# A change to a kernel

A Trainium2 kernel in raw Bass. Each change is traced through the code before it is run; then its result is given, and at the end why.

## The inputs

From the reference program:

~~~python
kernel_name = 'mk_macaron_d1_jaxref_r4_6227c6'
_drawn_inputs = setup_inputs
def setup_inputs(seed: int=0):
    np.random.seed(seed)
    _w = jnp.asarray
    def _L0_attn_setup():
        import jax, jax.numpy as jnp
        import numpy as np
        LAMBDA_0 = 1.0
        EPS = 1e-06
        key = jax.random.key(seed)
        ks = jax.random.split(key, 5)
        B, T, D, H = (4, 512, 256, 128)
        x = jax.random.normal(ks[0], (B, T, D), dtype=jnp.float32)
        Wq = jax.random.normal(ks[1], (H, D), dtype=jnp.float32) * D ** (-0.5)
        Wk = jax.random.normal(ks[2], (H, D), dtype=jnp.float32) * D ** (-0.5)
        Wv = jax.random.normal(ks[3], (H, D), dtype=jnp.float32) * D ** (-0.5)
        Wo = jax.random.normal(ks[4], (D, H), dtype=jnp.float32) * H ** (-0.5)
        bq = jnp.zeros((H,), jnp.float32)
        bk = jnp.zeros((H,), jnp.float32)
        bv = jnp.zeros((H,), jnp.float32)
        bo = jnp.zeros((D,), jnp.float32)
        return {'x': x, 'Wq': Wq, 'bq': bq, 'Wk': Wk, 'bk': bk, 'Wv': Wv, 'bv': bv, 'Wo': Wo, 'bo': bo}
    _L0_attn_in = _L0_attn_setup()
    def _L0_ffn_setup():
        import jax, jax.numpy as jnp
        import numpy as np
        EMB = 256
        FF = 4 * EMB
        def _ternary(w):
            scale = jnp.maximum(jnp.mean(jnp.abs(w)), 1e-08)
            w_t = jnp.clip(jnp.round(w / scale), -1.0, 1.0)
            return w + jax.lax.stop_gradient(w_t - w)
        key = jax.random.key(seed)
        kx, k1, k2, kb1, kb2 = jax.random.split(key, 5)
        x = jax.random.normal(kx, (4, 512, EMB), dtype=jnp.float32)
        lim1 = 1.0 / np.sqrt(EMB)
        lim2 = 1.0 / np.sqrt(FF)
        W1 = jax.random.uniform(k1, (FF, EMB), jnp.float32, -lim1, lim1)
        b1 = jax.random.uniform(kb1, (FF,), jnp.float32, -lim1, lim1)
        W2 = jax.random.uniform(k2, (EMB, FF), jnp.float32, -lim2, lim2)
        b2 = jax.random.uniform(kb2, (EMB,), jnp.float32, -lim2, lim2)
        return {'x': x, 'W1': W1, 'b1': b1, 'W2': W2, 'b2': b2}
    _L0_ffn_in = _L0_ffn_setup()
    _d = {'L0_attn_x': _L0_attn_in['x'], 'L0_attn_Wq': _L0_attn_in['Wq'], 'L0_attn_bq': _L0_attn_in['bq'], 'L0_attn_Wk': _L0_attn_in['Wk'], 'L0_attn_bk': _L0_attn_in['bk'], 'L0_attn_Wv': _L0_attn_in['Wv'], 'L0_attn_bv': _L0_attn_in['bv'], 'L0_attn_Wo': _L0_attn_in['Wo'], 'L0_attn_bo': _L0_attn_in['bo'], 'L0_ffn_W1': _L0_ffn_in['W1'], 'L0_ffn_b1': _L0_ffn_in['b1'], 'L0_ffn_W2': _L0_ffn_in['W2'], 'L0_ffn_b2': _L0_ffn_in['b2']}
    _x0 = _d['L0_attn_x']
    _d['L0_attn_x'] = jax.random.normal(jax.random.fold_in(jax.random.key(seed), 1), (8, 1024, 256), dtype=_x0.dtype)
    del _x0
    return _d
def setup_inputs(seed=0):
    import zlib
    import numpy as np
    out = dict(_drawn_inputs(seed))
    spreads = {'L0_attn_bq': (0.0, 0.1),
     'L0_attn_bk': (0.0, 0.1),
     'L0_attn_bv': (0.0, 0.1),
     'L0_attn_bo': (0.0, 2.0)}
    factors = {'L0_ffn_b1': 8.0, 'L0_ffn_b2': 200.0}
    for name, (base, spread) in spreads.items():
        noise = np.random.default_rng([zlib.crc32(name.encode()), seed]).standard_normal(out[name].shape)
        drawn = base * np.exp(spread * noise) if base else spread * noise
        out[name] = jnp.asarray(drawn.astype(out[name].dtype))
    for name, factor in factors.items():
        out[name] = (out[name] * factor).astype(out[name].dtype)
    return out
~~~

## The kernel

This version passes the check below. Parts that the changes do not touch are left out, as marked.

~~~python
from contextlib import ExitStack
from itertools import zip_longest
import concourse.bass as bass
from concourse import mybir
F32 = mybir.dt.float32
F16 = mybir.dt.float16
ALU = mybir.AluOpType
ACT = mybir.ActivationFunctionType
AX_X = mybir.AxisListType.X
P = 128
BATCH, T, D = 8, 1024, 256
H = 128
# ... lines 13 to 20 left out
NP = BATCH * CHUNKS
GROUP = 4
NG = NP // GROUP
# ... lines 24 to 27 left out
W = 32
RW = W // 2
NW = P // W
NQ = NP // 4
# ... lines 32 to 36 left out
class Places:
    def __init__(self, nc, at):
        self.nc, self.at = nc, at
    def __call__(self, name, shape, dt=F32):
        t = self.nc.alloc_sbuf_tensor_at(name, shape, dt, offset=self.at)
# ... lines 42 to 63 left out
class Preparation:
    def __init__(self, nc, ctx, a, c, ps, absw, below, raw, tmp):
        def sem(name):
            return ctx.enter_context(nc.semaphore(name))
# ... lines 68 to 95 left out
    def absolute(self, act, i):
        act.wait_ge(self.w_in[i], 16)
        for half in (slice(0, 1024), slice(1024, 2048)):
# ... lines 99 to 169 left out
def feed_forward_keys(nc, ctx, places, src, dst, m, c, a):
# ... lines 171 to 177 left out
    def sem(what):
        return ctx.enter_context(nc.semaphore(f"ffn1_{what}"))
# ... lines 180 to 339 left out
    def vector(v):
# ... lines 341 to 387 left out
        def units(q):
            rows = slice(q * W, (q + 1) * W)
# ... lines 390 to 584 left out
    def tensor(pe):
        def first_product(n, f):
# ... lines 587 to 591 left out
            elif f >= 3:
# ... lines 593 to 632 left out
    def last_tensor(pe, part):
# ... lines 634 to 637 left out
        elif part == 1:
# ... lines 639 to 642 left out
        elif part == 2:
# ... lines 644 to 647 left out
        elif part == 3:
# ... lines 649 to 651 left out
    def last_scalar(act, part):
# ... lines 653 to 656 left out
        elif part == 1:
# ... lines 658 to 661 left out
        elif part == 2:
            copy_uT(E, act)
            squares(E + 1, act)
        elif part == 3:
# ... lines 666 to 668 left out
    def last_vector(v, pivot):
# ... lines 670 to 672 left out
        elif pivot == 4:
            invert(E, v)
        elif pivot == 7:
            add_bias(E + 1, v)
        elif pivot == 10:
# ... lines 678 to 708 left out
def factorise(nc, ctx, name, m, c, a=None, places=None, keys=None):
    first = a is not None
    e = Names()
    e.early = None
    def sb(what, shape, dt=F32, at="last"):
        if first:
            return places[at](f"{name}_{what}", shape, dt)
        return ctx.enter_context(nc.sbuf_tensor(f"{name}_{what}", shape, dt))
    def psum(what, shape, dt=F32):
        return ctx.enter_context(nc.psum_tensor(f"{name}_{what}", shape, dt))
    def sem(what):
        return ctx.enter_context(nc.semaphore(f"{name}_{what}"))
    R = c.R
    M = R[:].rearrange("l (r b) x -> l r b x", b=2)[:, :, 1]
    prod = sb("rank_one", [P, RW + 1, W], F32, "raw")
    dl = sb("lane_dinv", [P, W])
    Tt = sb("T_turned", [P, RW, 96])
    T_of = Tt[:].rearrange("c r (b l) -> c (r b) l", b=2)
    dT = [sb(f"dinv_turned{r}", [P, W]) for r in range(NW)]
    nd = sb("minus_dinv", [P, NQ])
    Z = sb("panel", [P, NQ, P], F32, "Z")
    if first:
        YD = [sb(f"panel_over_d{k}", [P, NQ, P - W * (k + 1)]) for k in range(NW - 1)]
        Y = [sb(f"panel_done{k}", [P, NQ, P], F32, "Y") for k in range(NW)]
        y_base = [0] * NW
    else:
        panels = sb("panels", [P, 2, NQ * (96 + 64 + 32)])
        at = [0, NQ * 96, NQ * 160, NQ * 192]
        YD, Y = ([panels[:, i, at[k]:at[k + 1]].rearrange("p (n x) -> p n x", n=NQ) for k in range(NW - 1)]
                 for i in range(2))
        y_base = [W * (k + 1) for k in range(NW - 1)]
        ZR = sb("right_side", [P, NQ, P])
        YR = [m.T[:, NQ * k:NQ * (k + 1)] for k in range(NW)]
    works = [psum(f"work{i}", [P, NQ, P]) for i in range(1 if first else 2)]
    if first:
        wqv = sb("wqv", [P, DC, 2, H], F32, "raw")
        bq = sb("bq_column", [P, 1])
        NA = 3
        aT = [sb(f"aT{s}", [P, HC, DC, P], F32, "raw" if s < 2 else "last") for s in range(NA)]
        uT = sb("uT", [P, QV_MAX, HC, P], F32, "u")
        qT = sb("qT", [P, QV_MAX, HC, P], F32, "q")
        v_out = [sb(f"v{s}", [P, HC, H]) for s in range(2)]
        qT_v, uT_v, v_v = (y.rearrange("(g k) i j -> g i k j", k=HC) for y in (m.qT, m.uT, m.v))
        ps_q = psum("ps_q", [P, HC, P])
        ps_v = psum("ps_v", [P, HC, H])
        ps_dots = psum("ps_dots", [P, GROUP, P])
        dots_rows = sb("dots_rows", [NP, P])
    diag_done = sem("diagonal_done")
    lane_reset = sem("lane_reset")
    chain = sem("lane_chain")
    turned = sem("turned")
    taken = sem("diagonal_taken")
# ... lines 761 to 766 stand in the diff
    nd_done = sem("minus_dinv_done")
    stored = sem("stored")
    e.rows_in = [stored] * 4 if first else [sem(f"last_rows_in{q}") for q in range(4)]
    e.stored, e.all_stored = stored, 16 * 8 * NW
    if first:
        w_in = sem("wqv_in")
        a_in = [sem(f"aT_in{s}") for s in range(NA)]
        u_in = sem("uT_in")
        q_made = sem("q_product")
        q_done = sem("q_done")
        v_made = sem("v_product")
        v_done = sem("v_done")
        uq_done = sem("uq_done")
        dots_done = sem("dots_done")
        cleared = sem("T_cleared")
        rows_kept = sem("dots_rows_kept")
        rows_turned = sem("dots_rows_turned")
        q_stored = sem("q_stored")
        v_stored = [sem(f"v_stored{s}") for s in range(2)]
    def block_of(r):
        return slice(W * r, W * r + W)
    def rows_of(q):
        return slice(W * q, W * q + W)
    def y(k, cols):
        return slice(cols.start - y_base[k], cols.stop - y_base[k])
    def yd(k, cols):
        return slice(cols.start - W * (k + 1), cols.stop - W * (k + 1))
    def after(r):
        return slice(W * (r + 1), P)
    def fills_of(r):
        out = []
        if r > 0:
            if first or r < NW - 1:
                out.append("done")
            if not first:
                out.append("done right")
        if r < NW:
            if first or r < NW - 1:
                out.append("panel")
            if not first:
                out.append("panel right")
        return out
    fill_list = [(r, what) for r in range(NW + 1) for what in fills_of(r)]
    fill_number = {key: i for i, key in enumerate(fill_list)}
    turns = [x for r in range(NW + 1) for x in ([(r, "diagonal")] if r < NW else []) + [(r, f) for f in fills_of(r)]]
    turn_number = {key: i for i, key in enumerate(turns)}
    def area(r, what):
        return works[turn_number[r, what] % len(works)]
    def free(eng, r, what):
        before = turns[:max(0, turn_number[r, what] + 1 - len(works))]
        fills = [fill_number[x] for x in before if x[1] != "diagonal"]
        taken_of = [x[0] for x in before if x[1] == "diagonal"]
        if fills:
            eng.wait_ge(emptied, fills[-1] + 1)
        if taken_of:
            eng.wait_ge(taken, taken_of[-1] + 1)
    def emptied_of(eng, r, what):
        if (r, what) in fill_number:
            eng.wait_ge(emptied, fill_number[r, what] + 1)
    def inject_units(i, r, start):
        for b, q in bank_order():
            nc.tensor.matmul(works[i][rows_of(q), 4 * b:4 * b + 4, 0:W], c.ident[:, block_of(r)],
                             c.ident32[:].unsqueeze(1).to_broadcast([P, 4, W]), start=start, stop=False,
                             skip_group_check=True)
    def slot(n):
        return next(n - x[0] for x in QV_OF if n in x)
    def beside(r):
        return zip_longest(fills_of(r), QV_OF[r] if first and r < NW else ())
    def load_u(sp, r):
        if r and QV_OF[r]:
            sp.wait_ge(dots_done, sum(1 for y in QV_OF[:r] if y))
        for n in QV_OF[r]:
            keys.u_stored(sp, n)
            sp.dma_start(uT[:, slot(n)], uT_v[n]).then_inc(u_in, 16)
    def first_loads(sp):
        w_v = a["WqkvT"].rearrange("(c p) n -> p c n", p=P)
        for i in range(2):
            sp.dma_start(wqv[:, :, i], w_v[:, :, 2 * i * H:(2 * i + 1) * H]).then_inc(w_in, 16)
        sp.dma_start(bq[:], a["bqkv"][0:H].rearrange("(p o) -> p o", o=1)).then_inc(w_in, 16)
        for s in range(NA):
            keys.a_stored(sp, s)
            sp.dma_start(aT[s][:], m.aT[s]).then_inc(a_in[s], 16)
    def sync(sp):
        def load(n):
            s = n % NA
            keys.a_stored(sp, n)
            sp.wait_ge(v_made, n - NA + 1)
            sp.dma_start(aT[s][:], m.aT[n]).then_inc(a_in[s], 16)
        def store_q(n):
            sp.wait_ge(q_done, n + 1)
            sp.dma_start(qT_v[n], qT[:, slot(n)]).then_inc(q_stored, 16)
        def store_v(n):
            s = n % 2
            sp.wait_ge(v_done, n + 1)
            sp.dma_start(v_v[n], v_out[s][:]).then_inc(v_stored[s], 16)
        def keep_d(r):
            sp.wait_ge(turned, r + 1)
            for q in range(4):
                sp.dma_start(m.dinv[block_of(r), NQ * q:NQ * (q + 1)], dT[r][rows_of(q), 0:NQ]
# ... lines 866 to 884 stand in the diff
            for g in range(4):
                pairs = slice(NQ * g, NQ * (g + 1))
                sp.dma_start(m.KK[:, pairs], m.qT[pairs].rearrange("n i j -> i n j")).then_inc(stored, 16)
        for r in range(NW + 1):
            if r:
                keep_d(r - 1)
                if first and r < NW:
                    load_u(sp, r)
            if r == NW and e.early is not None:
                e.early(sp)
            if first and r:
                keep_rows(r - 1)
            if not first and r == NW - 1:
                fetch_q()
                for k in range(NW - 1):
                    keep_rows(k)
            if not first and r == NW:
                keep_rows(r - 1)
            if first and r < NW:
                for n in QV_OF[r]:
                    store_q(n)
                    if n + NA < NSTEP:
                        load(n + NA)
                    store_v(n)
                    if n < 2:
                        keys.last_sync(sp, n)
        if first:
            sp.wait_ge(q_stored, 16 * NSTEP)
            for s in range(2):
                sp.wait_ge(v_stored[s], 16 * NSTEP // 2)
        if e.early is None:
# ... lines 916 to 922 stand in the diff
            links[0] += 1
            ins.then_inc(chain, 1)
            return links[0]
        def take(r):
            if first or r:
                v.wait_ge(diag_done, r + 1 if first else r)
            else:
                v.wait_ge(e.first_blocks, e.all_blocks)
            nc.vector.transpose(M[:, 0:RW, 0:W].rearrange("l r (h p) -> l r h p", h=2),
                                area(r, "diagonal")[:, :, 0:W].rearrange("i p (r h) -> i r h p", h=2)).then_inc(taken, 1)
            v.wait_ge(taken, r + 1)
            v.wait_ge(lane_reset, r + 1)
        def leaf(r):
            for j in range(W):
                v.wait_ge(chain, links[0])
                if j % 2 == 0:
                    row = note(nc.vector.stream_shuffle(R[:, j, j:W + j + 1], M[:, j // 2, j:W + j + 1],
                                                        [i % 16 for i in range(W)]))
                    second = note(nc.vector.stream_shuffle(M[:, RW, j:W + j + 2], M[:, j // 2, j:W + j + 2],
                                                           [16 + i % 16 for i in range(W)]))
                    v.wait_ge(chain, row)
                pivot_row = M[:, RW:RW + 1] if j % 2 else R[:, j:j + 1]
                i = nc.vector.reciprocal(dl[:, j:j + 1], pivot_row[:, 0, j:j + 1])
                if j == W - 1:
                    note(i)
                    break
                note(i)
                if j % 2 == 0:
                    v.wait_ge(chain, second)
                end = RW if j % 2 else RW + 1
                r0 = (j + 1) // 2
                n = end - r0
                window = slice(j + 1, W + j + 1)
                shape = [P, n, W]
                note(nc.vector.tensor_tensor(prod[:, :n], M[:, r0:end, j:j + 1].to_broadcast(shape),
                                             pivot_row[:, :, window].to_broadcast(shape), ALU.mult))
                v.wait_ge(chain, links[0])
                i = nc.vector.scalar_tensor_tensor(out=M[:, r0:end, window], in0=prod[:, :n],
                                                   scalar=dl[:, j:j + 1], in1=M[:, r0:end, window],
                                                   op0=ALU.mult, op1=ALU.subtract, reverse1=True)
                note(i)
                if first and r == 0:
                    keys.last_vector(v, j)
            v.wait_ge(chain, links[0])
        def turn(r):
            if r:
                v.wait_ge(filled, fill_number[r, "done" if first else "done right"] + 1)
            nc.vector.transpose(Tt[:, :, 0:2 * W].rearrange("c r (b l) -> c r b l", b=2),
                                R[:, 0:W, W:].rearrange("l (r b) x -> l r b x", b=2))
            nc.vector.transpose(dT[r][:], dl[:]).then_inc(turned, 1)
        def over_d(r):
            v.wait_ge(turned, r + 1)
            for half in range(2):
                pr = slice(8 * half, 8 * half + 8)
# ... lines 977 to 984 left out
        def empty_half():
            what = "done" if first else "done right"
            v.wait_ge(filled, fill_number[NW, what] + 1)
            for b in (2, 3):
                pr = slice(4 * b, 4 * b + 4)
                i = nc.vector.tensor_copy((Y if first else YR)[NW - 1][:, pr], area(NW, what)[:, pr])
            i.then_inc(half_emptied, 1)
        def times_q(r, which):
            v.wait_ge(u_in, 16 * QV_OF[r].stop)
            for n in which:
                v.wait_ge(q_done, n + 1)
                nc.vector.tensor_tensor(uT[:, slot(n)], uT[:, slot(n)], qT[:, slot(n)], ALU.mult
                                        ).then_inc(uq_done, 1)
        for r in range(NW):
            take(r)
            leaf(r)
            turn(r)
            if r < NW - 1:
                if first:
                    times_q(r, QV_OF[r][:3])
                over_d(r)
                if first:
                    times_q(r, QV_OF[r][3:])
            elif first:
                times_q(r, QV_OF[r])
        empty_half()
    def scalar(act):
        def copy(dst, src):
            return nc.scalar.activation(dst, src, ACT.Copy)
        def reset(r):
            if r:
                act.wait_ge(turned, r)
            copy(M[:, 0:RW, W:], c.lane_ident[:]).then_inc(lane_reset, 1)
        def next_block(r):
            cols = slice(W * (r + 1), W * (r + 2))
            for half in (1, 0):
                pr = slice(8 * half, 8 * half + 8)
                if half:
                    act.wait_ge(next_done, r + 1)
                else:
                    act.wait_ge(yd_done, 2 * r + 1)
                copy(Y[r][:, pr, y(r, cols)], area(r + 1, "diagonal")[:, pr, W:2 * W]).then_inc(y_done, 1)
        def clear(i):
            zeros = c.ident[block_of(i), after(i)]
            copy(m.T[block_of(i), :, after(i)], zeros.unsqueeze(1).to_broadcast([W, NP, P - W * (i + 1)])
                 ).then_inc(cleared, 1)
        def empty(r, what):
            work = area(r, what)
            act.wait_ge(filled, fill_number[r, what] + 1)
            for b in range(2 if r == NW else 4):
                pr = slice(4 * b, 4 * b + 4)
                if what == "done":
                    k = r - 1
                    if first:
                        i = copy(Y[k][:, pr, 0:W * (k + 1)], work[:, pr, 0:W * (k + 1)])
                    if k < NW - 2:
# ... lines 1041 to 1046 stand in the diff
                    if first and r:
                        i = copy(Z[:, pr, 0:W * r], work[:, pr, 0:W * r])
                else:
                    i = copy(ZR[:, pr], work[:, pr])
            if what == "done" and r - 1 < NW - 2:
                k = r - 1
                cols = after(k + 1)
                for p in range(NQ):
                    i = nc.scalar.activation(YD[k][:, p, yd(k, cols)], work[:, p, cols], ACT.Copy,
                                             scale=nd[:, p:p + 1])
            if what == "panel" and first:
                i = copy(Z[:, :, block_of(r)], c.ident32[:].unsqueeze(1).to_broadcast([P, NQ, W]))
            i.then_inc(emptied, 1)
        def qv(n):
            s = n % 2
            act.wait_ge(q_made, n + 1)
            if slot(n) == 0 and n:
                act.wait_ge(q_stored, 16 * n)
                act.wait_ge(uq_done, n)
            nc.scalar.activation(qT[:, slot(n)], ps_q[:], ACT.Identity, bias=bq[:, 0:1]).then_inc(q_done, 1)
            act.wait_ge(v_made, n + 1)
            if n > 1:
                act.wait_ge(v_stored[s], 16 * (n // 2))
            copy(v_out[s][:], ps_v[:]).then_inc(v_done, 1)
        def keep_dots():
            act.wait_ge(dots_done, sum(1 for y in QV_OF if y))
            copy(dots_rows[:], ps_dots[0:NP, 0]).then_inc(rows_kept, 1)
            act.wait_ge(rows_turned, 1)
            copy(m.uq[:], ps_dots[:, 1, 0:NP])
        if first:
            for ready in keys.prep.ready:
                act.wait_ge(ready, 1)
        reset(0)
        if first:
            act.wait_ge(w_in, 48)
            keys.last_scalar(act, 0)
            qv(0)
            keys.last_scalar(act, 1)
            qv(1)
            keys.last_scalar(act, 2)
            empty(0, "panel")
            qv(2)
            keys.last_scalar(act, 3)
            qv(3)
            keys.last_scalar(act, 4)
            qv(4)
            qv(5)
            keys.all_stored(act)
            reset(1)
# ... lines 1096 to 1098 left out
        for r in range(1 if first else 0, NW + 1):
            if 0 < r < NW - 1:
                act.wait_ge(turned, r)
                nc.scalar.mul(nd[:], dT[r - 1][:, 0:NQ], -1.0).then_inc(nd_done, 1)
# ... lines 1103 to 1115 left out
    def tensor(pe):
        def done(r, what):
# ... lines 1118 to 1121 left out
            cols = after(r) if what == "done" and not first else slice(0, P)
            for p, q in tile_order():
                i = nc.tensor.matmul(work[rows_of(q), p, cols], T_of[rows_of(q), :, p], src[rows_of(q), p, cols],
                                     start=True, stop=True)
            i.then_inc(filled, 1)
        def inject(work, r, src, cols, dst, alone):
            for b, q in bank_order():
                i = nc.tensor.matmul(work[rows_of(q), 4 * b:4 * b + 4, dst], c.ident[:, block_of(r)],
                                     src[:, NQ * q + 4 * b:NQ * q + 4 * b + 4, cols],
                                     start=True, stop=alone, skip_group_check=not alone)
            return i
        def reduce(work, r, opened, ranges):
            i, seen = None, set()
            for p, q in tile_order():
                for k in range(r):
                    for src, cols, dst in ranges(k):
                        start = not opened and (p // 4, q) not in seen
                        seen.add((p // 4, q))
                        i = nc.tensor.matmul(work[rows_of(q), p, dst],
                                             YD[k][rows_of(q), p, yd(k, block_of(r))],
                                             src[rows_of(q), p, cols], start=start, stop=(k == r - 1),
                                             skip_group_check=True)
            return i
        def panel(r, what):
            free(pe, r, what)
            work = area(r, what)
            if what == "panel right":
                every = slice(0, P)
# ... lines 1150 to 1152 left out
                i = reduce(work, r, True, lambda k: [(YR[k], every, every)]) or i
            else:
                def ranges(k):
# ... lines 1156 to 1158 left out
                    if k == r - 1:
                        return [(Y[k], slice(0, P), slice(0, P))]
                    left = (Y[k], slice(0, W * (k + 1)), slice(0, W * (k + 1)))
# ... lines 1162 to 1167 left out
        def diagonal(r):
            free(pe, r, "diagonal")
            work = area(r, "diagonal")
            i = inject(work, r, m.KK, block_of(r), slice(0, W), r == 0)
            if not first:
                inject_units(turn_number[r, "diagonal"] % 2, r, False)
            for p, q in tile_order():
                for k in range(r - 1):
                    nc.tensor.matmul(work[rows_of(q), p, 0:W], YD[k][rows_of(q), p, yd(k, block_of(r))],
                                     Y[k][rows_of(q), p, y(k, block_of(r))], start=False, stop=False,
# ... lines 1178 to 1180 left out
        def finish_diagonal(r):
# ... lines 1182 to 1184 left out
            pe.addr_align(256, offset=128, max_nops=0)
            pe.wait_ge(turned, r)
            for p, q in tile_order():
                i = nc.tensor.matmul(work[rows_of(q), p, W:2 * W], T_of[rows_of(q), :, p],
                                     Z[rows_of(q), p, block_of(r)], start=False, stop=True,
# ... lines 1190 to 1193 left out
            for p, q in tile_order():
                i = nc.tensor.matmul(work[rows_of(q), p, 0:W], YD[k][rows_of(q), p, 0:W],
                                     Y[k][rows_of(q), p, y(k, block_of(r))], start=False, stop=True,
# ... lines 1197 to 1199 left out
            s = n % NA
            pe.wait_ge(a_in[s], 16 * (n // NA + 1))
            if n:
                pe.wait_ge(q_done, n)
            for d in range(DC):
                i = nc.tensor.matmul(ps_q[:], wqv[:, d, 0], aT[s][:, :, d], start=(d == 0), stop=(d == DC - 1))
            i.then_inc(q_made, 1)
            if n:
                pe.wait_ge(v_done, n)
            for j in range(HC):
                for d in range(DC):
                    i = nc.tensor.matmul(ps_v[:, j], aT[s][:, j, d], wqv[:, d, 1],
                                         start=(d == 0), stop=(d == DC - 1))
            i.then_inc(v_made, 1)
        def dots(r):
            if not QV_OF[r]:
                return
            if r == 0:
                keys.turned_free(pe)
            pe.wait_ge(uq_done, QV_OF[r].stop)
            for n in QV_OF[r]:
                for j in range(HC):
                    at = n * HC + j
                    i = nc.tensor.matmul(ps_dots[0:NP, 0], c.ones_at[:, NP - 1 - at:2 * NP - 1 - at],
                                         uT[:, slot(n), j], start=(at == 0), stop=(at == NP - 1))
            i.then_inc(dots_done, 1)
        def turn_dots():
            pe.wait_ge(rows_kept, 1)
            nc.tensor.transpose(ps_dots[:, 1, 0:NP], dots_rows[:], c.ident[0:NP, 0:NP]).then_inc(rows_turned, 1)
        if first:
            keys.last_tensor(pe, 0)
            diagonal(0)
            pe.wait_ge(w_in, 48)
            keys.last_tensor(pe, 1)
            qv(0)
            keys.last_tensor(pe, 2)
            qv(1)
            keys.last_tensor(pe, 3)
            panel(0, "panel")
            qv(2)
            diagonal(1)
            qv(3)
            keys.last_tensor(pe, 4)
            qv(4)
            qv(5)
            finish_diagonal(1)
        else:
            e.products.tensor(pe)
# ... lines 1248 to 1253 stand in the diff
            opened = r >= NW - 1
            for what, n in beside(r):
                if what is not None:
                    (done if what.startswith("done") else panel)(r, what)
                elif not opened:
                    diagonal(r + 1)
                    opened = True
                if n is not None:
                    qv(n)
            if not opened:
                diagonal(r + 1)
            if first and r == NW:
                dots(r - 1)
                turn_dots()
            if r < NW - 1:
                finish_diagonal(r + 1)
    if first:
        e.first_loads, e.load_u = first_loads, load_u
    if not first:
        e.works, e.panels, e.Z, e.ZR, e.Tt = works, panels, Z, ZR, Tt
        e.inject_units = inject_units
    e.emptied, e.half_emptied, e.all_emptied = emptied, half_emptied, len(fill_list)
    e.sync, e.vector, e.scalar, e.tensor = sync, vector, scalar, tensor
    return e
def gram(nc, ctx, m, c, e):
    uT_v = m.uT.rearrange("(g k) i j -> g i k j", k=GROUP)
    def sem(what):
        return ctx.enter_context(nc.semaphore(f"gram_{what}"))
    group = [P, GROUP, P]
    NU = 4
    uT = [e.panels[:, 0, 512 * i:512 * i + 512].rearrange("p (k x) -> p k x", k=GROUP) for i in range(NU)]
    ps_t, ps_b = ([e.works[1][:, 8 * i + 4 * s:8 * i + 4 * s + 4] for s in range(2)] for i in range(2))
    ps_g, ps_r = ps_t, ps_b
    u_in = [sem(f"uT_in{i}") for i in range(NU)]
    t_done, Tt_done, b_done, B_done, g_done, kk_done, r_done, right_done = (
        sem(x) for x in ("T_turned", "T_turned_kept", "b_product", "B_done", "g_product", "kk_done", "right_product",
                         "right_done"))
    rest = slice(W, P)
    def pairs(n):
        return slice(GROUP * n, GROUP * n + GROUP)
    def sync(sp):
        for n in range(NG):
            if n >= NU:
                sp.wait_ge(b_done, n - NU + 1)
            sp.dma_start(uT[n % NU], uT_v[n]).then_inc(u_in[n % NU], 16)
    W_diag = sem("diagonal_blocks")
    def vector(v):
        def keep(n, cols):
            nc.vector.tensor_copy(m.KK[:, pairs(n), cols], ps_b[n % 2][:, :, cols])
            shape = [P, GROUP, cols.stop - cols.start]
            nc.vector.tensor_tensor(m.W[:, pairs(n), cols], ps_b[n % 2][:, :, cols],
                                    m.dinv[:, pairs(n)].unsqueeze(2).to_broadcast(shape),
                                    ALU.mult).then_inc(B_done, 1)
        for n in range(NG):
            v.wait_ge(b_done, n + 1)
            if n < NG - 1:
                keep(n, slice(0, P))
            else:
                keep(n, slice(0, W))
                keep(n, rest)
    def scalar(act):
        def copy_t(n):
            act.wait_ge(t_done, n + 1)
            nc.scalar.activation(m.W[:, pairs(n)], ps_t[n % 2], ACT.Copy).then_inc(Tt_done, 1)
        def copy_g(n):
            act.wait_ge(g_done, n + 1)
            nc.scalar.activation(m.KK[:, pairs(n), rest], ps_g[n % 2][:, :, rest], ACT.Copy).then_inc(kk_done, 1)
        def copy_right(n):
            act.wait_ge(r_done, n + 1)
            nc.scalar.activation(m.W[:, pairs(n)], ps_r[n % 2], ACT.Copy).then_inc(right_done, 1)
# ... lines 1324 to 1328 left out
    def tensor(pe):
        def turn(n):
            if n > 1:
                pe.wait_ge(Tt_done, n - 1)
            for k in range(GROUP):
                i = nc.tensor.transpose(ps_t[n % 2][:, k], m.T[:, GROUP * n + k], c.ident[:])
            i.then_inc(t_done, 1)
        def times_u(n):
# ... lines 1337 to 1340 left out
            for k in range(GROUP):
                i = nc.tensor.matmul(ps_b[n % 2][:, k], m.W[:, GROUP * n + k], uT[n % NU][:, k], start=True, stop=True)
            i.then_inc(b_done, 1)
        def first_block(n):
            q = n // 4
            rows = slice(W * q, W * q + W)
            pe.wait_ge(B_done, n + 1)
            for k in range(GROUP):
                x = GROUP * n + k
# ... lines 1350 to 1362 left out
    def tensor_rest(pe):
        pe.wait_ge(Tt_done, NG)
        pe.wait_ge(B_done, NG + 1)
        for n in range(NG):
            if n > 1:
                pe.wait_ge(kk_done, n - 1)
            for k in range(GROUP):
                x = GROUP * n + k
# ... lines 1371 to 1374 left out
            for k in range(GROUP):
                x = GROUP * n + k
# ... lines 1377 to 1384 left out
def outputs_feed_forward(nc, ctx, x1, dst, m, c, a, e):
    x_v, o_v = (y.rearrange("(b c t) d -> c t b d", b=BATCH, t=P) for y in (x1, dst))
    v_v = m.v.rearrange("(g k) i j -> g i k j", k=GROUP)
# ... lines 1388 to 1390 left out
    def sem(what):
        return ctx.enter_context(nc.semaphore(f"out_{what}"))
    group = [P, GROUP, P]
    v0, vd, zT, sc, oT, M = ([m.T[:, 8 * i + 4 * s:8 * i + 4 * s + 4] for s in range(2)] for i in range(6))
    x = [m.T[:, 48 + 8 * s:56 + 8 * s].rearrange("p (t a) d -> p t (a d)", t=GROUP) for s in range(2)]
    x2 = [c.R[:, 16 * s:16 * s + 16].rearrange("p (t a) d -> p t (a d)", t=GROUP) for s in range(2)]
# ... lines 1397 to 1414 left out
    banks = [y[:, 4 * b:4 * b + 4] for y in (e.works[1], e.works[0]) for b in range(4)]
    ps_s, ps_o = banks[0], banks[1]
    ps_r = banks[2].rearrange("p (j a) x -> p j (a x)", j=2)
    ps_h = [y.rearrange("p a x -> p (a x)") for y in banks[3:6]]
    ps_y = [y[:, 0:2].rearrange("p a x -> p (a x)") for y in banks[6:8]]
    w_in = sem("w_in")
    bv_in = sem("bv_in")
    v_in, x_in, stored, turned = ([sem(f"{y}{s}") for s in range(2)]
                                  for y in ("v_in", "x_in", "stored", "turned"))
    s_done_all = sem("s_done")
    biased = sem("v_plus_bias")
    (vd_done, xb_done, z_done, zT_done, s_done, sc_done, o_done, oT_done, m_done, M_done, r_done, x2_done) = (
        sem(y) for y in ("vd_done", "x_plus_bias", "z_turned", "zT_done", "s_product", "sc_done", "o_product",
                         "oT_done", "m_product", "M_done", "r_product", "x2_done"))
    (bn_done, stats_done, ve_done, rstd_done, xn_done, xh_done, xl_done, x2b_done, h_done, g_done, hl_done,
     y_done, xo_done) = (
        sem(y) for y in ("bn_done", "stats_done", "ve_done", "rstd_done", "xn_done", "xh_done", "xl_done",
                         "x2_plus_bias", "h_done", "g_done", "hl_done", "y_done", "xo_done"))
    NALL = NBLOCK + 6
    def on(n, what, *more):
        if 0 <= n < NBLOCK:
            what(n, *more)
    def crossed(eng, n):
        if n:
            eng.wait_ge(turned[(n - 1) % 2], 32 * ((n - 1) // 2 + 1))
    def load_v(sp, n):
        if n > 1:
            sp.wait_ge(vd_done, n - 1)
        sp.dma_start(v0[n % 2], v_v[n]).then_inc(v_in[n % 2], 16)
    def load_x(sp, n):
        if n > 1:
            sp.wait_ge(x2_done, 2 * (n - 1))
        half = GROUP * (n % 2)
        sp.dma_start(x[n % 2], x_v[n // 2, :, half:half + GROUP]).then_inc(x_in[n % 2], 16)
    def early(sp):
        sp.wait_ge(e.stored, e.all_stored)
        load_v(sp, 0)
        sp.dma_start(bv[:], a["bqkv"][2 * H:].partition_broadcast(P)).then_inc(bv_in, 16)
        sp.dma_start(bo[:], a["bo"].partition_broadcast(P)).then_inc(w_in, 16)
        sp.dma_start(wo[:], a["WoT"]).then_inc(w_in, 16)
    def sync(sp):
        def turn(n):
            s = n % 2
            sp.wait_ge(xh_done, n + 1)
            if n > 1:
                sp.wait_ge(h_done, FC * (n - 1))
            sp.dma_start_transpose(xTh[s][:].rearrange("p t d x -> p (t d) x"),
                                   xh[:].rearrange("p t d -> p (t d)")).then_inc(turned[s], 16)
            sp.wait_ge(xl_done, n + 1)
            sp.dma_start_transpose(xTl[s][:].rearrange("p t d x -> p (t d) x"),
# ... lines 1465 to 1471 stand in the diff
                load_v(sp, n + 1)
            on(n - 2, turn)
            if n < NBLOCK - 1:
                load_x(sp, n + 1)
    def gpsimd(pool):
        def scale_v(n):
            s = n % 2
            pool.wait_ge(v_in[s], 16 * (n // 2 + 1))
            nc.gpsimd.tensor_tensor(v0[s], v0[s], bv[:].unsqueeze(1).to_broadcast(group), ALU.add
                                    ).then_inc(biased, 1)
            pool.wait_ge(biased, n + 1)
            if n > 1:
                pool.wait_ge(m_done, n - 1)
            nc.gpsimd.tensor_tensor(vd[s], v0[s],
                                    s_over_d[:, GROUP * n:GROUP * n + GROUP].unsqueeze(2).to_broadcast(group),
                                    ALU.mult).then_inc(vd_done, 1)
        def add_bias(n):
            pool.wait_ge(x_in[n % 2], 16 * (n // 2 + 1))
            nc.gpsimd.tensor_tensor(x[n % 2], x[n % 2], bo[:].unsqueeze(1).to_broadcast([P, GROUP, D]),
                                    ALU.add).then_inc(xb_done, 1)
        def rsqrt(k):
            pool.wait_ge(stats_done, k + 1)
            nc.gpsimd.tensor_tensor(ve[:], mv[:, :, 1], c.eps[:], ALU.add).then_inc(ve_done, 1)
            pool.wait_ge(ve_done, k + 1)
            wait(pool, xn_done, k)
            nc.gpsimd.tensor_tensor(rstd[:], ve[:], c.minus_half[:], ALU.pow).then_inc(rstd_done, 1)
        def split(k):
            pool.wait_ge(xh_done, k + 1)
            crossed(pool, k)
            nc.gpsimd.tensor_tensor(xl[:], xn, xh[:], ALU.subtract).then_inc(xl_done, 1)
        def add_bias2(k):
            pool.wait_ge(xn_done, k + 1)
            nc.gpsimd.tensor_tensor(x2[k % NX], x2[k % NX], c.hb2[:].unsqueeze(1).to_broadcast([P, BT, D]),
                                    ALU.add).then_inc(x2b_done, 1)
        pool.wait_ge(bv_in, 16)
        pool.wait_ge(s_done_all, 2)
        scale_v(0)
        pool.wait_ge(w_in, 32)
        for n in range(NALL):
            on(n - 2, split)
            on(n + 1, scale_v)
            on(n, add_bias)
            on(n - 3, add_bias2)
            on(n - 1, rsqrt)
    def vector(v):
        def mask(n):
            v.wait_ge(s_done, n + 1)
            if n > 1:
# ... lines 1520 to 1525 left out
        def residual(n, half):
            rows = slice(2 * half, 2 * half + 2)
# ... lines 1528 to 1585 left out
                if f == 5:
                    on(n - 1, stats)
                if f in (2, 4, 6):
                    on(n - 4, finish, (f - 2) // 2)
            on(n - 4, finish, BT - 1)
    def scalar(act):
        def copy_zT(n):
            act.wait_ge(z_done, n + 1)
            if n > 1:
                act.wait_ge(s_done, n - 1)
            nc.scalar.activation(zT[n % 2], ps_s, ACT.Copy).then_inc(zT_done, 1)
        def copy_oT(n):
            act.wait_ge(o_done, n + 1)
            if n > 1:
                act.wait_ge(r_done, 2 * (n - 1))
            nc.scalar.activation(oT[n % 2], ps_o, ACT.Copy).then_inc(oT_done, 1)
        def high(k):
            act.wait_ge(xn_done, k + 1)
            crossed(act, k)
            nc.scalar.activation(xh[:], xn, ACT.Copy).then_inc(xh_done, 1)
        def gelu(k, f):
            act.wait_ge(h_done, FC * k + f + 1)
            if f == 0 and k > 1:
                act.wait_ge(y_done, BT * (k - 1))
            nc.scalar.activation(hh[k % 2][:, f], ps_h[f % 3], ACT.Gelu, bias=c.b1[:, f:f + 1])
            nc.scalar.activation(ps_h[f % 3], ps_h[f % 3], ACT.Gelu,
                                 bias=c.b1[:, f:f + 1]).then_inc(g_done, 1)
        def store(k):
            act.wait_ge(xo_done, BT * (k + 1))
            if k > 1:
                act.wait_ge(stored[k % 2], 16 * (k // 2))
            half = GROUP * (k % 2)
            act.dma_start(o_v[k // 2, :, half:half + GROUP], x2[k % NX]).then_inc(stored[k % 2], 16)
        for n in range(NALL):
            for f in range(FC):
                on(n - 3, gelu, f)
                if f == 0:
                    on(n - 2, high)
                    on(n, copy_zT)
                if f == 2:
                    on(n - 5, store)
                if f == 6:
                    on(n, copy_oT)
        for s in range(2):
            act.wait_ge(stored[s], 16 * NBLOCK // 2)
    def tensor(pe):
        def turn_z(n):
            wait(pe, sc_done, n)
            if n == 0:
# ... lines 1635 to 1641 stand in the diff
            i.then_inc(z_done, 1)
        def scores(n):
            pe.wait_ge(zT_done, n + 1)
            for k in range(GROUP):
                i = nc.tensor.matmul(ps_s[:, k], zT[n % 2][:, k], m.KK[:, GROUP * n + k], start=True, stop=True)
            i.then_inc(s_done, 1)
        def attend(n, half):
            s = n % 2
            if half == 0:
                pe.wait_ge(sc_done, n + 1)
                pe.wait_ge(vd_done, n + 1)
                if n:
                    pe.wait_ge(M_done, n)
                else:
                    pe.wait_ge(s_done_all, 4)
            for k in (2 * half, 2 * half + 1):
                nc.tensor.matmul(ps_o[:, k], vd[s][:, k], sc[s][:, k], start=True, stop=False)
                i = nc.tensor.matmul(ps_o[:, k], M[s][:, k], m.KK[:, GROUP * n + k], start=False, stop=True)
            if half:
                i.then_inc(o_done, 1)
        def state(n):
            pe.wait_ge(oT_done, n + 1)
            for k in range(GROUP):
                i = nc.tensor.matmul(ps_o[:, k], m.W[:, GROUP * n + k], vd[n % 2][:, k], start=True, stop=True)
            i.then_inc(m_done, 1)
        def project_out(n, half):
            if n == 0 and half == 0:
                pe.wait_ge(w_in, 32)
            pe.wait_ge(oT_done, n + 1)
            wait(pe, x2_done, 2 * n + half)
            for k in range(2):
                i = nc.tensor.matmul(ps_r[:, k], oT[n % 2][:, 2 * half + k], wo[:], start=True, stop=True)
            i.then_inc(r_done, 1)
        def first_product(k, f):
            s = k % 2
            if f == 0:
                pe.wait_ge(turned[s], 32 * (k // 2 + 1))
            if k and f < 2:
                pe.wait_ge(hl_done, FC * k + f - 1)
            elif f >= 3:
                pe.wait_ge(hl_done, FC * k + f - 2)
            j = 0
            for d in range(DC):
                for part in (xTh, xTl):
                    ins = nc.tensor.matmul(ps_h[f % 3], c.w1[:, d, f * P:(f + 1) * P], part[s][:, :, d],
                                           start=(j == 0), stop=(j == 2 * DC - 1))
                    j += 1
            ins.then_inc(h_done, 1)
        def second_product(k, t, half):
# ... lines 1691 to 1720 left out
def keys_and_inverses(nc, src, dst, m, c, a, at_T):
    with ExitStack() as ctx:
        sizes = {"Y": NW * NQ * P * 4, "raw": 16384, "Z": NQ * P * 4, "u": 14336, "q": 14336,
# ... lines 1724 to 1783 left out
def macaron(nc, a, out):
# ... lines 1785 to 1790 left out
    with ExitStack() as ctx:
        c = Names()
        constants(nc, ctx, c)
        with ExitStack() as own:
# ... lines 1795 to 1798 left out
            m.T = own.enter_context(nc.sbuf_tensor("T", [P, NP, P], F32))
            keys_and_inverses(nc, a["x"], x1, m, c, a, at_T)
            m.W = own.enter_context(nc.sbuf_tensor("W", [P, NP, P], F32))
# ... lines 1802 to 1828 left out
~~~

## The check

Each version is built for the chip and then run in the instruction-level simulator with its race detector on. The run must end, and the outputs must be finite and agree with the reference within bounds. A version can fail by a data race, a semaphore race, a deadlock, NaN or inf, wrong values, a read of memory that it has not written, or a refusal by the build. The simulator fills memory that was never written with NaN and refuses most reads of bytes that still belong to an earlier tile. The race detector takes semaphore waits and drains, with what follows from them, as order. Queue order serves between TensorE's matmuls and transposes, except in the row-tile case below; on another engine it does not order a compute instruction's write after an earlier compute instruction's read, whatever the distance. It also counts as data races, when nothing orders them, two engines on one PSUM bank and 32-partition quadrant, reads included; two matmuls from different row tiles of one tiling mode into one bank and quadrant; and two Pool instructions in which different Q7 cores both read or both write the same 16 partitions, the cores being counted from each operand's start partition. A wait on an engine's compute instruction covers its earlier compute instructions. Most reads of SBUF or PSUM bytes last written under another tensor's name are refused, padding included.

## Change 1, to the kernel above

~~~diff
--- before.py
+++ after.py
@@ -761,6 +761,7 @@
     filled = sem("filled")
     emptied = sem("emptied")
     half_emptied = sem("half_emptied")
+    first_bank = None if first else sem("first_bank_emptied")
     next_done = sem("next_product")
     y_done = sem("y_done")
     yd_done = sem("yd_done")
@@ -866,19 +867,23 @@
                              ).then_inc(stored, 16)
         def keep_rows(r):
             what = "done" if first else "done right"
+            if not first and r == NW - 1:
+                sp.wait_ge(first_bank, 1)
+                sp.dma_start(m.W[block_of(r), 0:GROUP], YR[r][rows_of(0), 0:GROUP]).then_inc(e.rows_in[0], 16)
             sp.wait_ge(emptied, fill_number[r + 1, what] + 1)
             if r == NW - 1:
                 sp.wait_ge(half_emptied, 1)
             if not first:
                 sp.wait_ge(filled, fill_number[NW - 1, "panel right"] + 1)
             for q in range(4):
-                pairs = slice(NQ * q, NQ * (q + 1))
                 if first:
+                    pairs = slice(NQ * q, NQ * (q + 1))
                     cols = slice(0, W * (r + 1))
                     sp.dma_start(m.T[block_of(r), pairs, cols], Y[r][rows_of(q), :, cols]
                                  ).then_inc(stored, 16)
                 else:
-                    sp.dma_start(m.W[block_of(r), pairs], YR[r][rows_of(q)]
+                    i = GROUP if r == NW - 1 and q == 0 else 0
+                    sp.dma_start(m.W[block_of(r), NQ * q + i:NQ * (q + 1)], YR[r][rows_of(q), i:NQ]
                                  ).then_inc(e.rows_in[q] if r == NW - 1 else stored, 16)
         def fetch_q():
             sp.wait_ge(diag_done, NW - 1)
@@ -916,7 +921,7 @@
             sp.wait_ge(stored, e.all_stored)
             if not first:
                 for q in range(4):
-                    sp.wait_ge(e.rows_in[q], 16)
+                    sp.wait_ge(e.rows_in[q], 16 if q else 32)
     def vector(v):
         links = [0]
         def note(ins):
@@ -1041,6 +1046,8 @@
                         i = copy(Y[k][:, pr, y(k, after(k + 1))], work[:, pr, after(k + 1)])
                 elif what == "done right":
                     i = copy(YR[r - 1][:, pr], work[:, pr])
+                    if r == NW and b == 0:
+                        i.then_inc(first_bank, 1)
                 elif what == "panel":
                     if r < NW - 1:
                         i = copy(Z[:, pr, after(r)], work[:, pr, after(r)])
@@ -1248,6 +1255,8 @@
             e.products.tensor_rest(pe)
         for r in range(1 if first else 0, NW + 1):
             if r == NW:
+                if not first:
+                    pe.addr_align(256, offset=128, max_nops=0)
                 pe.wait_ge(turned, NW)
             if first and 0 < r < NW:
                 dots(r - 1)
@@ -1465,7 +1474,7 @@
                                    xl[:].rearrange("p t d -> p (t d)")).then_inc(turned[s], 16)
         load_v(sp, 1)
         for q in range(4):
-            sp.wait_ge(e.rows_in[q], 16)
+            sp.wait_ge(e.rows_in[q], 16 if q else 32)
         load_x(sp, 0)
         for n in range(NALL):
             if 0 < n < NBLOCK - 1:
@@ -1635,7 +1644,9 @@
                 pe.wait_ge(e.stored, e.all_stored)
                 pe.wait_ge(e.emptied, e.all_emptied)
                 pe.wait_ge(e.half_emptied, 1)
-            if n % 4 == 0:
+            if n == 1:
+                pe.wait_ge(e.rows_in[0], 32)
+            elif n % 4 == 0:
                 pe.wait_ge(e.rows_in[n // 4], 16)
             for k in range(GROUP):
                 i = nc.tensor.transpose(ps_s[:, k], m.W[:, GROUP * n + k], c.ident[:])
~~~

### Trace

1. Hunks in order.
- 761: new semaphore `first_bank`, absent when `first`.
- 866: at r = 3 of the last factorise, an early DMA of `YR[3][0:32, 0:4]` into `m.W[96:128, 0:4]`, incrementing `e.rows_in[0]` by 16. The later q = 0 DMA shrinks to columns 4:16.
- 916: final SP wait on `rows_in[0]` rises to 32.
- 1041: the ACT copy of bank 0 at r = 4 increments `first_bank`.
- 1248: an `addr_align` before PE's wait on `turned`.
- 1465: the wait before `load_x(sp, 0)` rises to 32 for q = 0.
- 1635: `turn_z(1)` waits `rows_in[0]` at 32, while `turn_z(0)` keeps 16.

2. `first_bank`. In the last factorise `empty(4, "done right")` runs `for b in range(2 if r == NW else 4)`, so b = 0 and b = 1. The increment `if r == NW and b == 0: i.then_inc(first_bank, 1)` fires once, on the copy into `YR[3][:, 0:4]`, which is `m.T[:, 48:52]`. The later `i.then_inc(emptied, 1)` sits on the b = 1 instruction, so no single instruction carries both. The `if what == "done"` tail does not apply to "done right". The value reaches 1 once and SP waits for 1, so this semaphore is sound. With `first` true it is None, but both uses require `not first` or the "done right" branch, which `fills_of` appends only when not first.

3. Does the early DMA read finished bytes? It reads `YR[3]` partitions 0:32, pairs 0:4, written by the b = 0 copy that `first_bank` covers. ACT's b = 1 copy writes pairs 4:8, and `empty_half` writes pairs 8:16. These are disjoint bytes of `m.T`, so no overlap is pending. The source is closed by `sp.wait_ge(first_bank, 1)`.

4. Does the early DMA overwrite a live part of `m.W`? The wait `sp.wait_ge(filled, fill_number[NW - 1, "panel right"] + 1)` now comes after the early DMA within this call. However, SP's loop at r = NW - 1 first runs `for k in range(NW - 1): keep_rows(k)`, and each of those calls executes the same wait on the same queue before r = 4 is reached. The early DMA is therefore still behind that wait, and the suspicion closes.

5. Shapes and coverage. With GROUP = 4 and NQ = 128/8... the constant needs resolving: `works` have `[P, NQ, P]` with banks of 4 pairs and b in 0..3, so NQ = 16 and NP = 64. At r = 3, q = 0: i = 4, destination `m.W[96:128, 4:16]`, source `YR[3][0:32, 4:16]`. Both are 32 x 12 x 128. For q = 1, i = 0 and the range is 16:32. Together with the early piece all 64 pairs are written once, with no overlapping destinations.

6. The `stored` count. `all_stored` is 16·8·4 = 512, or 32 DMAs. In the last factorise these are `keep_d` 4 x 4 = 16, `fetch_q` 4, and `keep_rows(0..2)` 3 x 4 = 12, giving 32. The r = 3 pieces go to `rows_in`, so the total is unchanged.

7. Increments of `rows_in[0]`. Two SP DMAs now add to it: A (pairs 0:4) and B (pairs 4:16). The total is 32. SP's waits at 32 and PE's `pe.wait_ge(e.rows_in[0], 32)` at n = 1 need both in full, so these are sound. `load_x(sp, 0)`, which overwrites `m.T` 48:56, stays behind both.

8. What of `turn_z(0)`? For n = 0, `n == 1` is false and `n % 4 == 0` is true, so it executes `pe.wait_ge(e.rows_in[0], 16)`. It then transposes `m.W[:, 0:4]`, whose partitions 96:128 come from A. Question: can 16 be reached without A being complete?
SP's sequence is: wait `first_bank`, issue A, wait `emptied`, wait `half_emptied`, wait `filled`, issue B. Nothing in it waits on `rows_in[0]`, so A may still be in flight when B is issued. In time, B needs only ACT's b = 1 copy and the vector copies of banks 2 and 3, a short way after bank 0.

9. Does another wait on PE separate them? Before the transposes at n = 0, PE waits `e.stored` for 512, `e.emptied` for all, and `e.half_emptied` for 1. None depends on A's completion: A counts only in `rows_in[0]`. In fact `emptied` and `half_emptied` are the very conditions that release B, so B is likely to be in flight while PE waits for 16.

10. Does queue order make A's increments come first? The Trainium skill's page "DMA: Bandwidth & Descriptors" says a DMA runs on up to 16 engines, each posting its own +1, that completion is not FIFO per issuing engine, and that two DMAs in flight sharing one semaphore let the lower wait pass before the earlier DMA has landed. With 32 partitions on each side, each DMA can spread over 16 engines. For instance, A with 12 increments and B with 4 gives 16, and PE would read pairs 0:4 with part of A missing.
So the wait for 16 can be met by different increments, and B's increments are not ordered with that wait.

11. Is there a pattern that would excuse it? Other shared semaphores in the printed code are waited at the total (`w_in` 48 or 32, `turned` in steps of 32) or have the next DMA held until the earlier wait passed: `load_u` waits `dots_done` before adding to `u_in`. `v_in` and `a_in` are separated by slot. The 16 here is a partial value of a sum with both contributors free, so none of those protections applies.

12. Remaining hunks. In `addr_align`, the arguments equal those of the printed call in `finish_diagonal`; it touches no operand. The wait for n = 4, 8, 12 uses `rows_in[1..3]` at 16, each fed by one DMA. Pairs 4:16, needed for n = 1..3, are covered by n = 1's wait for 32 in PE's queue. No cycle appears: A needs only ACT's copy, and B needs nothing of PE's later stage.

13. Weighing. Buffers, coverage and totals close. The one open place is PE's `rows_in[0] >= 16` against DMAs A and B, both issued without an intervening wait on `rows_in[0]`. It is present in the program's order on every schedule as a semaphore ambiguity; the data race on `m.W[96:128, 0:4]` follows from it only as a consequence. The forecast is a semaphore race at `turn_z(0)`.

Verdict before the run: it fails with a semaphore race (chance of passing: 10 in 100).

### Result

The version failed with a semaphore race.

~~~text
SemaphoreRace: PE (I-13315) waits for semaphore $199 ldl_last_rows_in0 >= 16, which can be met by SP (I-8235) (incremented it to 16) and also by SP (I-8239) (incremented it to 32): on hardware the wait may pass after either.
~~~

## Trying a fix

Steps 8 to 10 found this fault: PE's wait for `ldl_last_rows_in0 >= 16` in `turn_z(0)` can count increments of SP's second piece (message total 32) instead of only the early piece (total 16). The second piece must start after the first has landed, so a wait on SP is the smallest cure.

~~~diff
--- before.py
+++ after.py
@@ -874,4 +874,6 @@
             if r == NW - 1:
                 sp.wait_ge(half_emptied, 1)
+                if not first:
+                    sp.wait_ge(e.rows_in[0], 16)
             if not first:
                 sp.wait_ge(filled, fill_number[NW - 1, "panel right"] + 1)
~~~

Only the early piece can now bring `rows_in[0]` to 16; the second piece's increments come after those, so PE's wait for 16 is unambiguous and the totals of 32 stand. No deadlock arises: the early piece needs only `first_bank`. The guard keeps the first factorise, where `rows_in` is `stored`, unchanged, and no semaphore is added. The remaining risk is a second fault in `addr_align` or in left-out lines, hidden by the first. Chance of passing: 90 in 100.

The patched version passed the check.

The run confirms that the check accepts the added wait; the patched version was not run on a chip. The patch cures the fault but orders more than needed: the q = 1 to 3 pieces, on semaphores of their own, now also wait for the early piece. "The second piece must start after the first has landed" is false: a separate semaphore would also do. "needs only `first_bank`" is false too: SP has earlier waits, such as `keep_d`'s on `turned`.

## Why change 1 failed

A wait for part of a total identifies one DMA only if the other's increments are ordered after that DMA's own, or after the wait. The Trainium skill's page "DMA: Bandwidth & Descriptors" gives the reason: up to 16 engines post separate +1s. Before the change one DMA fed `rows_in[0]`, so 16 was its full count. On a chip the transpose could read stale rows of `m.W`; the page reports such stale reads on trn2.

The trace in hindsight. The forecast was right, and by the real cause. Steps 8 to 10 decided it. The count of 32 `stored` DMAs (16 + 4 + 12, giving 512) recounts correctly.

One statement is incomplete. Step 11, "`load_u` waits `dots_done` before adding to `u_in`", holds from one call to the next for r > 0: `dots_done` comes after `times_q` has passed its wait on `u_in`. Within one `load_u`, though, a DMA for each n of `QV_OF[r]` adds to `u_in`, and none is held until an earlier one has landed. What protects these is that `times_q` waits for `16 * QV_OF[r].stop`, the total issued so far. Step 12's "A needs only ACT's copy" is too narrow: SP also reaches A only after its earlier waits. No cycle follows, since the patched version keeps that order on SP and its run ended.

To carry over. When one DMA is split in two on the same semaphore, check each wait below the new total: unless the second DMA is held until the first has completed, or its increments are ordered after that wait, the wait cannot identify which piece landed.
